# A change to a kernel

A Trainium2 kernel in raw Bass. Each change is traced through the code before it is run; then its result is given, and at the end why.

## The inputs

The reference program's inputs, by name, type and shape:

~~~text
L0_attn_z: float32 [4, 512, 128]
L0_attn_Wqkv: float32 [128, 384]
L0_attn_Wout: float32 [128, 128]
L0_ffn_centroids: float32 [8, 128]
L0_ffn_Wp: float32 [128, 128]
L0_ffn_bp: float32 [128]
L0_ffn_W1: float32 [8, 128, 512]
L0_ffn_b1: float32 [8, 512]
L0_ffn_W2: float32 [8, 512, 128]
L0_ffn_b2: float32 [8, 128]
L1_attn_Wq: float32 [128, 128]
L1_attn_bq: float32 [128]
L1_attn_Wk: float32 [128, 8]
L1_attn_bk: float32 [8]
L1_attn_Wv: float32 [128, 8]
L1_attn_bv: float32 [8]
L1_attn_Wo: float32 [128, 128]
L1_attn_bo: float32 [128]
L1_ffn_w_gate: float32 [352, 128]
L1_ffn_w_up: float32 [352, 128]
L1_ffn_w_down: float32 [128, 352]
~~~

## The kernel

This version passes the check below. Parts that the changes do not touch are left out, as marked.

~~~python
from contextlib import ExitStack
import concourse.bass as bass
import numpy as np
from concourse import mybir
F32 = mybir.dt.float32
BF16 = mybir.dt.bfloat16
F32R = mybir.dt.float32r
I32 = mybir.dt.int32
ALU = mybir.AluOpType
ACT = mybir.ActivationFunctionType
AX = mybir.AxisListType
P = 128
B, T, D = 4, 512, 128
NB = T // P
NT = B * NB
H, DK = 16, 8
HG = 4
G = H // HG
VW = 32
E, F, FC = 8, 512, 4
HALVES = 2
TH = NT // HALVES
NTL = 2 * TH + E - 1
XG, YB = 4, 3
I = 352
BLK = 16
TERMS = 6
SR = TERMS * DK
# ... lines 29 to 35 left out
ST_BANK = (4, 5)
O_BANK = 6
M_BANK = 7
S_UNITS = [(3, (0, 1)), (3, (2, 3)), (2, (0, 1)), (2, (2, 3)), (1, (0, 1, 2, 3)), (0, (0, 1, 2, 3))]
NS = len(S_UNITS)
KB_AT = {0: (0, 512), 1: (512, 384), 3: (896, 128), 2: (1024, 256)}
PW = 1280
NV = 2 * HG + HG // 2
ALONE = 2 * NS
def attention_order(layer):
    first = [("LN", 0, 0, 0), ("NORM", 0, 0, 0), ("XT", 0, 0, 0), ("Q", 0, 0, 0)]
    first += [("QS", 0, 0, 0), ("QH", 0, 0, 0)] * layer + [("K", 0, 0, 0), ("QM", 0, 0, 0)]
    first += [("KS", 0, 0, 0), ("KH", 0, 0, 0)] * layer + [("KM", 0, 0, 0), ("SPLITQ", 0, 0, 0), ("SPLITK", 0, 0, 0)]
    first += [("V", 0, 0, 0), ("LN", 1, 0, 0), ("NORM", 1, 0, 0)] + [("LOADA", 0, g, 0) for g in range(2)]
    steps = []
    for s in range(B + 2):
# ... lines 52 to 63 stand in the diff
            }[g]
            def scores(*units):
                return [("S", s, g, u) for u in units if s < B]
# ... lines 67 to 74 left out
            ahead = [("LOADA", s + (g + 2) // G, (g + 2) % G), ("LOADB", s - 1 + (g + 2) // G, (g + 2) % G)]
            if s == 0:
                ahead = ahead[:1] + [("LOADB", 0, g - 2)] * (g >= 2)
# ... lines 78 to 86 stand in the diff
    rounds = []
    last = HALVES * NTL
    for k in range(-2, last + 1):
        o = []
        for hf in range(HALVES):
            if k + 2 == hf * NTL:
                o += [("XG", hf * NTL + n, 0, 0) for n in range(XG)]
# ... lines 94 to 106 left out
LONE = 6
def fp4_order():
# ... lines 109 to 114 left out
    def rest(m):
# ... lines 116 to 137 left out
def merged(one, two):
    at = [((i + 0.5) / len(one), 0, i) for i in range(len(one))] + [((i + 0.5) / len(two), 1, i) for i in range(len(two))]
    return [(one, two)[w][i] for _, w, i in sorted(at)]
def network_order():
    def of(stage, steps):
        return [(stage, *step) for step in steps]
    def upto(steps, mark):
        at = steps.index(mark)
        return steps[:at], steps[at:]
    def setup(*names):
        return [("SETUP", n, 0, 0, 0) for n in names]
    (first0, steps0), (first1, steps1) = attention_order(0), attention_order(1)
# ... lines 150 to 176 stand in the diff
        put(8 + m * 5 // 8, pairs("SCAT", 2, m, 8 + m * 5 // 8))
        put(13 + m * 3 // 4, pairs("SCAT", 3, m, 13 + m * 3 // 4))
    for m, step in enumerate(quant):
        with_round[16 + 2 * m] += step
    at = NTL + 3
# ... lines 182 to 186 left out
    for m, step in enumerate(first1[:turn]):
# ... lines 188 to 202 left out
    beside, rest = upto(of("F", fp4_order()), ("F", "GU", LONE // NB, LONE % NB, 0))
    return o + merged(of("A1", steps1[B] + steps1[B + 1]), beside) + rest
def network(nc, z, wqkv, wout, cent, wp, bp, w1, b1, w2, b2, wq, bq, wk, bk, wv, bv, wo, bo,
            wg, wu, wd, rope_q, rope_k, pick, out):
    ctx = ExitStack()
    with ctx:
        def sb(name, shape, dt=F32):
            return ctx.enter_context(nc.sbuf_tensor(name, shape, dt))
        def sem(name):
            return ctx.enter_context(nc.semaphore(name))
        ps = ctx.enter_context(nc.psum_tensor("ps", [P, 8, 512], F32))
        misc = ps[:, M_BANK, :]
# ... lines 215 to 243 left out
        xnT = sb("xnT", [P, T])
        q32 = sb("q32", [P, 4, T])
        rot, rotk = q32[:, 0:2, :], q32[0:SR, 2:4, :]
        part = sb("part", [P, 2, 3, T], BF16)
        stA_all = sb("stA", [P, 2, 2 * HG, T], BF16)
        stA = stA_all[0:KR]
        stB = sb("stB", [KR, 2, 2 * HG, T], BF16)
        fill = sb("fill", [3, T], BF16)
# ... lines 252 to 258 stand in the diff
        oT = sb("oT", [P, T])
        rec = sb("rec", [P, NB, HG])
        on_all = sb("on_all", [P, 2, T])
        on, onT = on_all[:, 0, :].rearrange("p (n d) -> p n d", n=NB), on_all[:, 1, :]
        vraw1 = sb("vraw1", [P, 2, NB, DK])
        kA = sb("kA", [KR, B, T], BF16)
        w_hi = sb("w_hi", [P, E, F], F32R)
        w_lo = sb("w_lo", [P, E, F], F32R)
        w2_sb = sb("w2_sb", [P, E, FC, D])
        b1r = sb("b1r", [P, F], F32R)
# ... lines 269 to 289 left out
        rank = sb("rank", [P, NB, E])
# ... lines 291 to 295 left out
        pos = sb("pos", [P, 2, NB])
# ... lines 297 to 305 left out
        hT = pT0[:, 2 * F:4 * F].rearrange("p (s c) -> p s c", s=2)
        xg = pT0[:, 4 * F:4 * F + XG * P].rearrange("p (s c) -> p s c", s=XG)
        yb = pT0[:, 4 * F + XG * P:4 * F + (XG + YB) * P].rearrange("p (s c) -> p s c", s=YB)
# ... lines 309 to 315 stand in the diff
        wdT = sb("wdT", [P, 3, D])
        qs = sb("qs", [P, 3, 2, 48])
        w2f = w2_sb[:].rearrange("p e c n -> p (e c n)")
# ... lines 319 to 329 left out
        xs_d = [nc.dram_tensor(f"pairs_scratch{hf}", [NTL * P, D], F32).ap() for hf in range(HALVES)]
        ys_d = [nc.dram_tensor(f"outs_scratch{hf}", [NTL * P, D], F32).ap() for hf in range(HALVES)]
        dmx = nc.dram_tensor("max_scratch", [B, G, 3, HG, T], BF16).ap()
        ld_e = sem("ld_e")
        ld_f = sem("ld_f")
        ld_b = sem("ld_b")
        ld_we = sem("ld_we")
        scat = sem("scat")
# ... lines 338 to 345 stand in the diff
        cleared = sem("cleared")
        ld_w0 = sem("ld_w0")
        ld_w1 = sem("ld_w1")
        made = sem("made")
        made_w = sem("made_w")
        dve_seq = sem("dve_seq")
        pool_seq = sem("pool_seq")
        out_done = sem("out_done")
        cnt = {"dve": 0, "pool": 0}
        def link(eng, ins):
            which, s = ("dve", dve_seq) if eng is nc.vector else ("pool", pool_seq)
            cnt[which] += 1
            ins.then_inc(s, 1)
            eng.wait_ge(s, cnt[which])
        N = {n: sem(n) for n in ("stat", "norm", "rstd", "xt")}
        both = ("xnT q k v qhi khi qrest krest qmid kmid split vraw va store "
                "sc maxd mt negm mpart mstore st ex pv oTs ot on ont onTs wo xdone").split()
        rotary = "qs ks qf kf qsum ksum kacc kparts rotq rotk bias".split()
        A = []
        for layer in range(2):
            A.append({n: sem(f"{n}_{layer}") for n in both + rotary * layer})
        loads = {n: [sem(f"{n}{g}") for g in range(G)] for n in ("loadA", "loadB", "mload")}
        STORES = (6, 3)
        NLA = (2, 1)
        def loaded(layer, b):
            return 16 * (NLA[0] * B * layer + NLA[layer] * (b + 1))
        def attention_sync(sp, layer, name, b, g, u):
            a = A[layer]
            i = b * G + g
            hs = slice(g * HG, (g + 1) * HG)
            if name == "SPLITQ":
                sp.wait_ge(a["split"], b + 1 if layer else 2 * b + 1)
                sp.dma_start(dst[b, 0, 0:3].rearrange("g p t -> p g t"), part[:, 0, 0:3, :]).then_inc(a["store"], 16)
                sp.dma_start(dst[b, 0, 3:5].rearrange("g p t -> p g t"), part[:, 0, 0:2, :]).then_inc(a["store"], 16)
                sp.dma_start(dst[b, 0, 5], part[:, 0, 0, :]).then_inc(a["store"], 16)
            elif name == "SPLITK":
                if layer == 0:
                    sp.wait_ge(a["split"], 2 * b + 2)
                    for g0, g1, w in ((0, 3, 0), (3, 5, 1), (5, 6, 2)):
                        sp.dma_start(dst[b, 1, g0:g1].rearrange("g p t -> p g t"),
                                     part[:, 1, w:w + 1, :].broadcast_to([P, g1 - g0, T])).then_inc(a["store"], 16)
            elif name in ("LOADA", "LOADB"):
                st, ld, used, per = (stA, "loadA", "sc", NS) if name == "LOADA" else (stB, "loadB", "st", NV)
                ws = slice((g % 2) * HG, (g % 2 + 1) * HG)
                if name == "LOADA" and i == 0 and layer == 0:
                    sp.wait_ge(cleared, 3)
# ... lines 392 to 395 left out
                elif layer:
                    sp.wait_ge(A[0][used], (B * G - 1 + i) * per)
                if name == "LOADB" and i == 0 and layer == 0:
                    sp.wait_ge(ld_fill, 16)
                for c in range(NLA[layer]):
                    sp.dma_start(st[0:SR, c, ws, :],
                                 dst[b, c].rearrange("g (d h) t -> (g d) h t", h=H)[:, hs, :]).then_inc(loads[ld][g], 16)
                if name == "LOADB":
                    sp.wait_ge(a["mstore"], 16 * (i + 1))
# ... lines 405 to 411 stand in the diff
            a = A[layer]
            i = b * G + g
            if name == "S":
                qb, heads = S_UNITS[u]
                n = i * NS + u
                if u == 0:
                    pe.wait_ge(cleared, 3)
# ... lines 419 to 422 left out
                if alone and n:
                    pe.wait_ge(a["maxd"], n)
                elif layer and n == ALONE + 1:
                    pe.wait_ge(M["ge"], HALVES * NTL)
                elif n >= 2:
                    pe.wait_ge(a["maxd"], n - 1)
# ... lines 429 to 439 left out
                last.then_inc(a["sc"], 1)
# ... lines 441 to 520 left out
            elif name == "WO":
# ... lines 522 to 526 left out
                last.then_inc(a["wo"], 1)
# ... lines 528 to 536 left out
        def attention_scalar(act, layer, name, b, g, u):
            a = A[layer]
            i = b * G + g
            if name == "ST":
                n = i * NV + u
                if u == 0 and i >= 2:
                    act.wait_ge(a["pv"], i - 1)
                if n == 0 and layer:
                    act.wait_ge(M["y"], HALVES * NTL)
                    for r in range(YB):
                        act.wait_ge(st_y[r], 16 * uses(HALVES - 1, r, YB))
                act.wait_ge(a["st"], n + 1)
                src, dst_ = ps[:, ST_BANK[n % 2], :], powers(g, u)
                if u >= 2 * HG:
                    src = src.rearrange("p (h c) -> p h c", h=2)
# ... lines 552 to 562 stand in the diff
                    act.wait_ge(a["v"], b)
                act.activation(xnT[:], misc[:], ACT.Copy).then_inc(a["xnT"], 1)
            elif name in ("Q", "K") and layer == 0:
# ... lines 566 to 568 left out
                act.activation(part[:, "QK".index(name), 0, :], misc[:], ACT.Copy).then_inc(a[name.lower() + "hi"], 1)
            elif name in ("QH", "KH"):
# ... lines 571 to 576 left out
                elif layer:
                    act.wait_ge(A[0]["store"], 16 * STORES[0] * B)
                act.activation(part[0:m, c, 0, :], q32[0:m, 2 * c, :], ACT.Copy).then_inc(a[name[0].lower() + "hi"], 1)
            elif name in ("QM", "KM"):
                c, m = "QK".index(name[0]), (P, SR)[layer and name == "KM"]
                act.wait_ge(a[name[0].lower() + "rest"], b + 1)
                act.activation(part[0:m, c, 1, :], rest_of(layer, c)[0:m], ACT.Copy).then_inc(a[name[0].lower() + "mid"], 1)
            elif name == "V" and layer == 0:
# ... lines 585 to 587 left out
                act.activation(vraw[:, b % 2].rearrange("p n d -> p (n d)"), misc[:], ACT.Copy).then_inc(a["vraw"], 1)
            elif name == "PV":
                act.wait_ge(a["pv"], i + 1)
# ... lines 591 to 609 left out
                nc.vector.tensor_tensor(rest_of(0, c), misc, part[:, c, 0, :], ALU.subtract).then_inc(a[name.lower() + "rest"], 1)
# ... lines 611 to 659 left out
                nc.vector.tensor_reduce(mx[:, g % 2, qb, heads[0]:heads[0] + nh], src, AX.X, ALU.max).then_inc(a["maxd"], 1)
# ... lines 661 to 669 left out
                nc.vector.tensor_tensor(lo, mrest[:], mid, ALU.subtract).then_inc(a["mpart"], 1)
# ... lines 671 to 688 left out
        def attention_gpsimd(pool, layer, name, b, g, u):
# ... lines 690 to 696 left out
                nc.gpsimd.tensor_tensor(part[:, c, 2, :], rest_of(0, c), part[:, c, 1, :], ALU.subtract).then_inc(a["split"], 1)
# ... lines 698 to 703 left out
            elif name in ("QH", "KH"):
                c, m = "QK".index(name[0]), (P, SR)[name == "KH"]
                pool.wait_ge(a[name[0].lower() + "hi"], b + 1)
                nc.gpsimd.tensor_tensor(rest_of(1, c)[0:m], q32[0:m, 2 * c, :], part[0:m, c, 0, :],
                                        ALU.subtract).then_inc(a[name[0].lower() + "rest"], 1)
            elif name in ("QM", "KM"):
                c, m = "QK".index(name[0]), (P, SR)[name == "KM"]
                pool.wait_ge(a[name[0].lower() + "mid"], b + 1)
                nc.gpsimd.tensor_tensor(part[0:m, c, 2, :], rest_of(1, c)[0:m], part[0:m, c, 1, :],
                                        ALU.subtract).then_inc(a["kparts" if c else "split"], 1)
            elif name == "VA":
                pool.wait_ge(a["vraw"], b + 1)
                if b:
                    pool.wait_ge(a["pv"], b * G)
                if layer:
                    pool.wait_ge(N["norm"], 2 * B * layer + b + 1)
                    xs = x[:, b * NB:(b + 1) * NB, :]
                    nc.gpsimd.tensor_tensor(xs, xs, bob[:].unsqueeze(1).broadcast_to([P, NB, D]), ALU.add).then_inc(a["bias"], 1)
# ... lines 722 to 724 left out
                    nc.gpsimd.tensor_copy(vA[:, :, 0, 0:DK], vraw1[:, b % 2]).then_inc(a["va"], 1)
        def setup_sync(sp, name, c):
            if name == "LOAD":
# ... lines 728 to 738 stand in the diff
                sp.dma_start(w_lo[:, c, :].bitcast(F32), w1i[c]).then_inc(ld_we, 16)
                if c < E - 2:
                    sp.dma_start(w2_sb[:, c], w2[c].rearrange("(c p) n -> p c n", p=P)).then_inc(ld_we, 16)
            elif name == "LOADX":
                sp.wait_ge(ld_e, 32)
                sp.wait_ge(scat, 16 * 2 * TH)
                sp.wait_ge(N["xt"], B + 2)
                for e in range(E - 2, E):
                    sp.dma_start(w2_sb[:, e], w2[e].rearrange("(c p) n -> p c n", p=P)).then_inc(ld_e, 16)
            elif name == "LOADF":
                sp.wait_ge(A[0]["pv"], B * G)
                for c_, w in ((0, wg), (1, wu)):
                    sp.dma_start(w_in[:, c_, 0:2, :], w[0:2 * P, :].rearrange("(r p) k -> p r k", p=P)).then_inc(ld_f, 16)
                    sp.dma_start(w_in[0:I - 2 * P, c_, 2, :], w[2 * P:I, :]).then_inc(ld_f, 16)
                sp.dma_start(w_dn, wd).then_inc(ld_f, 16)
# ... lines 754 to 760 stand in the diff
                    last = pe.matmul(misc[0:n, k:k + 1], rows[0:1, row, 0:n], ones[0:1, 0:1], start=True, stop=True)
# ... lines 762 to 768 stand in the diff
                pe.matmul(misc[:, 0:E], ones[:], cpT2[:], start=True, stop=True).then_inc(bank, 1)
            elif name == "TW":
                pe.wait_ge(setup["su_wq"], c + 1)
                take(setup["su_took"], 4 + c)
# ... lines 773 to 799 left out
        def setup_vector(dve, name, c):
            v, took, bank = nc.vector, setup["su_took"], setup["su_bank"]
            if name == "CLEAR":
                v.memset(stA[:, 1].rearrange("p h t -> p (h t)"), 0.0).then_inc(cleared, 1)
            elif name == "QKCOLS":
                dve.wait_ge(ld_w0, 32)
                for n, w in ((0, wqp[0]), (1, wkp)):
                    v.tensor_copy(w[:].rearrange("p (d h) -> p d h", h=H),
                                  wqkv_sb[:, n * D:(n + 1) * D].rearrange("p (h d) -> p d h", h=H)).then_inc(made_w, 1)
# ... lines 809 to 814 left out
            elif name == "BROWS":
                dve.wait_ge(ld_b, 16 * 5)
                dve.wait_ge(made, MADE)
                dve.wait_ge(cleared, 3)
                link(v, v.tensor_scalar(row32i[:], row32i[:], 31, None, ALU.bitwise_and))
                link(v, v.tensor_copy(row32[:], row32i[:]))
                for r, raw in ((b1r, on_all[:, 0, :]), (b2r, on_all[:, 1, 0:D])):
                    link(v, v.memset(r[:].bitcast(F32), 0.0))
                    link(v, v.tensor_copy(r[0:E], raw[0:E]))
# ... lines 824 to 842 stand in the diff
                dve.wait_ge(bank, 2)
                link(v, v.tensor_copy(cpT[:], misc[:, 0:E]))
                v.tensor_tensor(cpT2[:], cpT[:], cpT[:], ALU.mult).then_inc(took, 1)
# ... lines 846 to 849 left out
            elif name == "QW":
                w = (w_in[:, 0].rearrange("p r k -> p (r k)"), w_in[:, 1].rearrange("p r k -> p (r k)"), w_dn)[c]
                m = w.shape[1]
                sc, inv = (qs[:, 0, k, 0:m // BLK] for k in range(2))
                if c == 0:
                    dve.wait_ge(ld_f, 16 * 5)
                    dve.wait_ge(A[0]["pv"], B * G)
                link(v, block_scales(w, m, sc, inv))
                link(v, binades(w, m, inv, tmp_w))
            elif name == "QV":
                w = (w_in[:, 0].rearrange("p r k -> p (r k)"), w_in[:, 1].rearrange("p r k -> p (r k)"), w_dn)[c]
                m = w.shape[1]
                sc = qs[:, 0, 0, 0:m // BLK]
                link(v, on_grid(v, m, tmp_w))
                scaled(v, m, w, sc, tmp_w).then_inc(setup["su_wq"], 1)
                dve.wait_ge(setup["su_wq"], c + 1)
# ... lines 866 to 872 left out
        def setup_rows_vector(dve):
            v = nc.vector
            dve.wait_ge(ld_w1, 16 * 12)
            w3 = wq1[:].rearrange("p (h d) -> p d h", h=H)
            half_d = DK // 2
# ... lines 878 to 882 left out
            v.tensor_copy(ks3[:, :, 0:half_d], wkv1[:, 0:1, half_d:].broadcast_to([P, TERMS, half_d]))
            v.tensor_copy(ks3[:, :, half_d:], wkv1[:, 0:1, 0:half_d].broadcast_to([P, TERMS, half_d]))
            b3 = rows[0:1, 1, :].rearrange("o (h d) -> o d h", h=H)
            v.tensor_copy(rows[0:1, 2, :].rearrange("o (d h) -> o d h", h=H), b3)
            v.tensor_copy(rows[0:1, 3, 0:D // 2].rearrange("o (d h) -> o d h", h=H), b3[:, half_d:, :])
            v.tensor_copy(rows[0:1, 3, D // 2:].rearrange("o (d h) -> o d h", h=H), b3[:, 0:half_d, :])
            k5, k6 = (rows[0:1, r, 0:SR].rearrange("o (g d) -> o g d", d=DK) for r in (5, 6))
# ... lines 890 to 898 stand in the diff
                pool.wait_ge(made, 7)
                nc.gpsimd.memset(vA[:, :, :, DK], 1.0).then_inc(made, 1)
                nc.gpsimd.memset(kA[:], 1.0).then_inc(made, 1)
                nc.gpsimd.iota(order8[:], pattern=[[-1, E]], base=E, channel_multiplier=0,
                               allow_small_or_imprecise_dtypes=True).then_inc(made, 1)
                nc.gpsimd.memset(onesb[:], 1.0).then_inc(made, 1)
                link(nc.gpsimd, nc.gpsimd.memset(earlier[:], 1.0))
                nc.gpsimd.affine_select(earlier[:], earlier[:], compare_op=ALU.is_ge, fill=0.0, base=-1,
                                        pattern=[[1, P]], channel_multiplier=-1).then_inc(made, 1)
                link(nc.gpsimd, nc.gpsimd.memset(lower8[:], 1.0))
                nc.gpsimd.affine_select(lower8[:], lower8[:], compare_op=ALU.is_ge, fill=0.0, base=-1,
                                        pattern=[[1, E], [-1, E]], channel_multiplier=0).then_inc(made, 1)
                nc.gpsimd.iota(fulls[:], pattern=[[P, E]], base=0, channel_multiplier=0,
                               allow_small_or_imprecise_dtypes=True).then_inc(made, 1)
                nc.gpsimd.iota(slots[:], pattern=[[1, NTL]], base=0, channel_multiplier=0,
                               allow_small_or_imprecise_dtypes=True).then_inc(made, 1)
                nc.gpsimd.iota(row32i[:], pattern=[[0, 1]], base=0, channel_multiplier=1).then_inc(made, 1)
# ... lines 916 to 922 stand in the diff
            if name == "LN":
                dve.wait_ge(*ready)
                if n:
# ... lines 926 to 946 left out
        def experts_sync(sp, name, n, *_):
            if name == "XG":
                hf, r = n // NTL, n % XG
                if n % NTL == 0:
                    sp.wait_ge(scat, 16 * 2 * TH * (hf + 1))
# ... lines 952 to 960 left out
        def experts_tensor(pe, take, name, b, e, f):
# ... lines 962 to 989 left out
            elif name == "REG":
                hf, k = n // NTL, n % NTL
# ... lines 992 to 1001 left out
            elif name == "H":
                hf, k = n // NTL, n % NTL
# ... lines 1004 to 1016 left out
                pe.matmul(bank, hot[:, hf, k:k + 1].broadcast_to([P, P]), b1r[:], start=False, stop=True).then_inc(M["h"], 1)
            elif name == "HT":
                pe.wait_ge(M["ge"], n + 1)
                if n:
                    pe.wait_ge(M["hT"], n)
                for c in range(FC):
                    last = pe.transpose(ps[:, ST_BANK[0], c * P:(c + 1) * P], h_sb[:, n % 2, c * P:(c + 1) * P], ident[:])
                last.then_inc(M["ht"], 1)
            elif name == "Y":
                hf, k = n // NTL, n % NTL
                pe.wait_ge(M["hT"], n + 1)
                if n:
                    pe.wait_ge(M["yb"], n)
                else:
                    pe.wait_ge(ld_e, 64)
                o = made_out
                w2e = w2_sb[:].rearrange("p e c d -> p (e c d)")
                for c in range(FC):
                    pe.matmul(o, hT[:, n % 2, c * P:(c + 1) * P], w2e[:, bass.ds(tiles[n] + c * D, D)],
                              start=(c == 0), stop=False)
                pe.matmul(o, hot[:, hf, k:k + 1].broadcast_to([P, P]), b2r[:], start=False, stop=True).then_inc(M["y"], 1)
        turned, made_out = ps[:, O_BANK, 0:P], ps[:, ST_BANK[1], 0:P]
        def experts_scalar(act, name, b, e, f):
# ... lines 1040 to 1049 stand in the diff
                if b:
# ... lines 1051 to 1057 stand in the diff
                if n >= 2:
                    act.wait_ge(M["ht"], n - 1)
                act.activation(h_sb[:, n % 2, :], ps[:, S_BANK[1] + n % 2, :], ACT.Gelu).then_inc(M["ge"], 1)
            elif name == "HT":
                act.wait_ge(M["ht"], n + 1)
                if n >= 2:
                    act.wait_ge(M["y"], n - 1)
                act.activation(hT[:, n % 2, :], ps[:, ST_BANK[0], :], ACT.Copy).then_inc(M["hT"], 1)
            elif name == "Y":
# ... lines 1067 to 1069 left out
                act.activation(yb[:, n % YB, :], made_out, ACT.Copy).then_inc(M["yb"], 1)
        def experts_vector(dve, name, b, e, f):
            v = nc.vector
            n = b
            if name in ("LN", "NORM"):
                if name == "NORM":
                    if b >= 2:
                        dve.wait_ge(A[0]["va"], b + 1)
                norm_vector(dve, B + b, name, b, (A[0]["xdone"], b + 1), xe[b // 2][:, b % 2 * NB:(b % 2 + 1) * NB, :])
# ... lines 1079 to 1086 stand in the diff
                mine = slice(b % 2 * NB, (b % 2 + 1) * NB)
                v.tensor_tensor(counted[:], chosen[:, 0, mine], chosen[:, 1, mine], ALU.add).then_inc(M["cnt"], 1)
            elif name == "RANK":
                dve.wait_ge(M["rank"], b + 1)
                link(v, v.tensor_copy(rank[:], misc[:, 0:NB * E].rearrange("p (t e) -> p t e", e=E)))
                v.tensor_reduce(e8[:, 2], misc[:, NB * E:2 * NB * E].rearrange("p (t e) -> p e t", e=E),
                                AX.X, ALU.add).then_inc(M["rkd"], 1)
            elif name == "POS":
                place_vector(dve, b)
            elif name == "XTT":
                dve.wait_ge(M["xtt"], n + 1)
# ... lines 1098 to 1100 left out
                v.tensor_tensor(x_lo[:, n % 2, :], turned, x_hi[:, n % 2, :].bitcast(F32),
                                ALU.subtract).then_inc(M["xsplit"], 1)
            elif name == "COMB":
# ... lines 1104 to 1111 left out
                ins.then_inc(M["acc"], 1)
        def place_vector(dve, b):
            v = nc.vector
            hf, second = b // 2, b % 2
            eee, tee, each = [P, E, E], [P, NB, E], [P, NTL, 2 * E]
            count, full, more, base, step, end = (e8[:, k] for k in (0, 1, 2, 3, 4, 5))
# ... lines 1118 to 1161 left out
            ins.then_inc(M["pos"], 1)
        def route_vector(dve, b, part):
            v = nc.vector
            eight = [P, NB, E]
            def each(ap):
                return ap.unsqueeze(2).broadcast_to(eight)
            def same(ap):
                return ap.unsqueeze(1).broadcast_to(eight)
            ss, rs, sc, xs, omx, m_, s_, w_ = (r1[:, k, :] for k in range(8))
# ... lines 1171 to 1197 stand in the diff
                link(v, v.tensor_tensor(b8, b8, same(order8[:]), ALU.mult))
                link(v, v.tensor_reduce(m_, b8, AX.X, ALU.max))
                link(v, v.tensor_tensor(oh, b8, each(m_), ALU.is_equal))
                if k == 0:
                    link(v, v.scalar_tensor_tensor(a8, oh, 1e30, a8, ALU.mult, ALU.add))
# ... lines 1203 to 1209 stand in the diff
                link(v, v.reciprocal(w_, s_))
                link(v, v.tensor_tensor(two[:, 1], two[:, 0], w_.unsqueeze(2).broadcast_to([P, NB, 2]), ALU.mult))
                for k in range(2):
                    link(v, v.tensor_copy(share[:, k, b * NB:(b + 1) * NB], two[:, 1, :, 1 - k]))
        def experts_gpsimd(pool, name, b, e, f):
            g_ = nc.gpsimd
            if name == "LN":
                norm_gpsimd(pool, B + b)
            elif name == "SQ":
                pool.wait_ge(M["xhT"], b + 1)
                g_.tensor_tensor(sq, xhT, xhT, ALU.mult).then_inc(M["sq"], 1)
            elif name == "R0":
                pool.wait_ge(M["r_b"], 2 * b + 1)
                g_.tensor_tensor(r1[:, 1, :], r1[:, 0, :], half[:, 0:NB], ALU.pow).then_inc(M["roots"], 1)
            elif name == "R3":
                pool.wait_ge(M["r_b"], 2 * b + 2)
                g_.tensor_tensor(two[:, 3], two[:, 2], phalf[:].rearrange("p (t k) -> p t k", t=NB), ALU.pow).then_inc(M["roots"], 1)
            elif name in ("SCAT", "GATH"):
                t, k = e // 2, e % 2
                hf, row = b // 2, b % 2 * NB + t
                if f:
                    pool.wait_ge(M["xtt"], f)
                at = bass.IndirectOffsetOnAxis(ap=pos_i[:, b, k, t:t + 1], axis=0)
# ... lines 1233 to 1239 stand in the diff
                        for r in range(YB):
                            pool.wait_ge(st_y[r], 16 * uses(hf, r, YB))
                        if hf:
                            pool.wait_ge(M["y"], HALVES * NTL)
                            pool.wait_ge(M["acc"], TH)
                        else:
                            pool.wait_ge(A[0]["wo"], B)
                            pool.wait_ge(scat, 16 * 2 * NT)
                    g_.indirect_dma_start(yg[hf][k][:, row, :], None, ys_d[hf], at).then_inc(ld_yg[b % 2], 16)
# ... lines 1249 to 1256 left out
        def fp4_tensor(pe, take, name, b, t, u):
# ... lines 1258 to 1264 left out
            elif name == "GU":
                if t == 0:
                    pe.wait_ge(R["xnT"], b + 1)
# ... lines 1268 to 1334 left out
        def fp4_vector(dve, name, b, t, u):
# ... lines 1336 to 1339 left out
            elif name == "QX":
# ... lines 1341 to 1343 left out
                sc, inv = (qs[:, 0, k, 0:T // BLK] for k in range(2))
# ... lines 1345 to 1357 left out
            elif name == "QH":
# ... lines 1359 to 1363 left out
                sc, inv = (qs[:, 1 + m % 2, k, 0:2 * I // BLK] for k in range(2))
# ... lines 1365 to 1390 left out
        def _(sp):
# ... lines 1392 to 1397 left out
            sp.dma_start(wq1[:], wq).then_inc(ld_w1, 16)
            sp.dma_start(wkv1[:, 0, :], wk).then_inc(ld_w1, 16)
            sp.dma_start(wkv1[:, 1, :], wv).then_inc(ld_w1, 16)
            sp.dma_start(wo_sb[1][:], wo).then_inc(ld_w1, 16)
            sp.dma_start(rq[:], rope_q.rearrange("c p t -> p c t")).then_inc(ld_w1, 16)
            sp.dma_start(rk[:], rope_k.rearrange("c p t -> p c t")).then_inc(ld_w1, 16)
            sp.dma_start(pick_sb[:], pick).then_inc(ld_w1, 16)
            sp.dma_start(rows[0:1, 0, :], bp.rearrange("(o d) -> o d", o=1)).then_inc(ld_w1, 16)
            sp.dma_start(rows[0:1, 1, :], bq.rearrange("(o d) -> o d", o=1)).then_inc(ld_w1, 16)
            sp.dma_start(rows[0:1, 4, 0:DK], bk.rearrange("(o d) -> o d", o=1)).then_inc(ld_w1, 16)
            sp.dma_start(bvb[:], bv.partition_broadcast(P)).then_inc(ld_w1, 16)
            sp.dma_start(bob[:], bo.partition_broadcast(P)).then_inc(ld_w1, 16)
            sp.dma_start(wp_sb[:], wp).then_inc(ld_e, 16)
            sp.dma_start(cent_sb[:], cent).then_inc(ld_e, 16)
            for r in (0, 32):
                sp.dma_start(on_all[r:r + E, 0, :], b1).then_inc(ld_b, 16)
                sp.dma_start(on_all[r:r + E, 1, 0:D], b2).then_inc(ld_b, 16)
            sp.dma_start(w1i, w1).then_inc(ld_b, 16)
            for stage, *step in order:
                if stage in ("A0", "A1"):
                    attention_sync(sp, int(stage[1]), *step)
                elif stage == "SETUP":
                    setup_sync(sp, *step[:2])
                elif stage == "M":
                    experts_sync(sp, *step)
            ov = out.rearrange("b (n p) d -> p b n d", p=P)
            for b in range(B):
# ... lines 1425 to 1431 stand in the diff
            pe.wait_ge(made, 3)
            free = [None]
            def take(s, value):
# ... lines 1435 to 1437 left out
            for stage, *step in order:
# ... lines 1439 to 1442 left out
                elif stage == "M":
                    experts_tensor(pe, take, *step)
                else:
                    fp4_tensor(pe, take, *step)
        @block.scalar
        def _(act):
# ... lines 1449 to 1454 stand in the diff
                    fp4_scalar(act, *step)
        @block.vector
        def _(dve):
            nc.vector.memset(stA[:, 0].rearrange("p h t -> p (h t)"), 0.0).then_inc(cleared, 1)
            nc.vector.memset(ones[:], 1.0).then_inc(made_w, 1)
            for stage, *step in order:
# ... lines 1461 to 1469 left out
        def _(pool):
# ... lines 1471 to 1474 left out
            for m, step, mul in ((mask_qk, -1, 1), (mask_kq, 1, -1)):
                link(nc.gpsimd, nc.gpsimd.memset(m[:], 0.0))
                nc.gpsimd.affine_select(m[:], m[:], compare_op=ALU.is_ge, fill=NEG, base=0,
                                        pattern=[[step, P]], channel_multiplier=mul).then_inc(made, 1)
            nc.gpsimd.memset(half[:], -0.5).then_inc(made, 1)
            nc.gpsimd.memset(phalf[:], 0.5).then_inc(made, 1)
            nc.gpsimd.memset(fill[:], 1.0).then_inc(made, 1)
            pool.wait_ge(made, 6)
            for stage, *step in order:
# ... lines 1484 to 1490 stand in the diff
                    fp4_gpsimd(pool, *step)
MADE = 16
# ... lines 1493 to 1495 left out
def shape_constants():
    pos = np.arange(T, dtype=np.float32)
# ... lines 1498 to 1521 left out
~~~

## The check

Each version is built for the chip and then run in the instruction-level simulator with its race detector on. The run must end, and the outputs must be finite and agree with the reference within bounds. A version can fail by a data race, a semaphore race, a deadlock, NaN or inf, wrong values, a read of memory that it has not written, or a refusal by the build. The simulator fills memory that was never written with NaN and refuses most reads of bytes that still belong to an earlier tile. The race detector takes semaphore waits and drains, with what follows from them, as order. Queue order serves between TensorE's matmuls and transposes, except in the row-tile case below; on another engine it does not order a compute instruction's write after an earlier compute instruction's read, whatever the distance. It also counts as data races, when nothing orders them, two engines on one PSUM bank and 32-partition quadrant, reads included; two matmuls from different row tiles of one tiling mode into one bank and quadrant; and two Pool instructions in which different Q7 cores both read or both write the same 16 partitions, the cores being counted from each operand's start partition. A wait on an engine's compute instruction covers its earlier compute instructions. Most reads of SBUF or PSUM bytes last written under another tensor's name are refused, padding included.

## Change 1, to the kernel above

~~~diff
--- before.py
+++ after.py
@@ -52,12 +52,13 @@
         o = []
         for g in range(G):
             turned = [("QS", s + 1, 0), ("QH", s + 1, 0)] * layer, [("KS", s + 1, 0), ("KH", s + 1, 0)] * layer
+            keys, ont = [("K", s + 1, 0), ("QM", s + 1, 0)], [("ONT", s - 2, 0)]
+            late = [keys, ont, turned[1]] if layer else [ont, keys, [("WO", s - 2, 0)]]
             misc = {
                 0: [[("MP", s - 1, 3)], [("MT", s - 1, 3), ("PV", s - 2, 3), ("VA", s - 1, 0)], [("XT", s + 1, 0)],
                     [("OT", s - 2, 3)], [("Q", s + 1, 0)], turned[0]],
-                1: [[("MP", s, 0)], [("MT", s, 0), ("PV", s - 1, 0)], [("K", s + 1, 0), ("QM", s + 1, 0)], [("ONT", s - 2, 0)],
-                    turned[1], [("OT", s - 1, 0), ("KM", s + 1, 0)]],
-                2: [[("MP", s, 1)], [("MT", s, 1), ("PV", s - 1, 1), ("SPLITQ", s + 1, 0), ("SPLITK", s + 1, 0)], [("WO", s - 2, 0)], [("LN", s + 2, 0)],
+                1: [[("MP", s, 0)], [("MT", s, 0), ("PV", s - 1, 0)], *late, [("OT", s - 1, 0), ("KM", s + 1, 0)]],
+                2: [[("MP", s, 1)], [("MT", s, 1), ("PV", s - 1, 1), ("SPLITQ", s + 1, 0), ("SPLITK", s + 1, 0)], [("WO", s - 2, 0)] * layer, [("LN", s + 2, 0)],
                     [("OT", s - 1, 1)], []],
                 3: [[("MP", s, 2)], [("MT", s, 2), ("PV", s - 1, 2)], [("V", s + 1, 0)], [("NORM", s + 2, 0)],
                     [("OT", s - 1, 2)], []],
@@ -78,9 +79,9 @@
             o += [(n, b, k, 0) for n, b, k in ahead if b < B]
         steps.append(o)
     return first, steps
-ROUTING = [("LN", "NORM"), ("XT",), ("XH", "SQ"), ("DOT", "R0"), ("R1",), ("R2",), ("R3",), ("R4",)]
+ROUTING = ["LN", "NORM", "XT", "XH", "SQ", "DOT", "R0", "R1", "RA", "RB", "R2", "R3", "R4", "CNT", "RANK", "POS"]
 def routing_order(b):
-    return [(n, b, 0, 0) for names in ROUTING for n in names] + [(n, b, 0, 0) for n in ("CNT", "RANK", "POS")]
+    return [(n, b, 0, 0) for n in ROUTING]
 def pairs(name, b, n, tile=0):
     return (name, b, n, tile)
 def experts_order():
@@ -150,27 +151,29 @@
     o = of("A0", first0[:1]) + setup("QKCOLS") + of("A0", first0[1:2]) + setup("CLEAR")
     before, after = upto(of("A0", first0[2:]), ("A0", "LN", 1, 0, 0))
     o += before + setup("ROWS", "COLS", "CENT", "CENTP", "CENTT", "CNORM") + after + setup("ONES", "LOAD")
-    o += of("A0", steps0[0]) + setup("BROWS") + merged(of("A0", steps0[1]), [("SETUP", "LOADE", e, 0, 0) for e in range(E)]) + of("A0", steps0[2]) + setup("FILL")
+    o += of("A0", steps0[0]) + setup("BROWS") + merged(of("A0", steps0[1]), [("SETUP", "LOADE", e, 0, 0) for e in range(E)])
     def flat(lists):
         return [step for r in lists for step in r]
     route = [of("M", routing_order(b)) for b in range(B)]
     scatter, gather = ([[("M", *pairs(n, b, m)) for m in range(2 * NB)] for b in range(B)] for n in ("SCAT", "GATH"))
     weights = [("SETUP", "WS", e, 0, 0) for e in range(E)]
-    late = 3 * len(steps0[B - 1]) // 4
-    o += merged(of("A0", steps0[B - 1][:late]), route[0])
-    o += merged(of("A0", steps0[B - 1][late:]), route[1][:3] + scatter[0][:3])
+    zeros = [("SETUP", "FILL", n, 0, 0) for n in range(HALVES * NTL)]
+    first, rest = upto(of("A0", steps0[2]), ("A0", "WO", 0, 0, 0))
+    o += merged(first, zeros[:NTL]) + rest[:1]
+    last, rest3 = upto(of("A0", steps0[3]), ("A0", "S", 3, 3, 0))
+    o += merged(merged(rest[1:] + last, route[0]), merged(weights, zeros[NTL:]))
+    o += merged(rest3, route[1][:3] + scatter[0][:2])
     late = 3 * len(steps0[B]) // 4
-    o += merged(merged(of("A0", steps0[B][:late]), weights[:6]), merged(route[1][3:], scatter[0][3:]))
-    o += merged(of("A0", steps0[B][late:]), route[2][:3] + scatter[1][:3] + weights[6:])
-    o += merged(of("A0", steps0[B + 1]), scatter[1][3:]) + setup("LOADX", "LOADF")
+    o += merged(of("A0", steps0[B][:late]), merged(route[1][3:], scatter[0][2:]))
+    o += merged(of("A0", steps0[B][late:]) + of("A0", steps0[B + 1]), route[2][:3] + scatter[1]) + setup("LOADX", "LOADF")
     rounds = [of("M", r) for r in experts_order()]
     quant = [[("SETUP", n, c, 0, 0)] for c in range(3) for n in ("QW", "QV", "TW")]
     with_round = {r: [] for r in range(len(rounds))}
     def put(r, *steps):
         with_round[r] += of("M", steps)
-    for r, names in enumerate((("XH", "SQ"), ("DOT",), ("R0",), ("R1",), ("R2", "R3"), ("R4",), ("CNT", "RANK"), ("POS",))):
+    for r, names in enumerate((("XH", "SQ"), ("DOT",), ("R0",), ("R1", "RA", "RB"), ("R2", "R3"), ("R4",), ("CNT", "RANK"), ("POS",))):
         put(r, *((n, 2, 0, 0) for n in names))
-    for r, names in ((0, ("LN",)), (1, ("NORM",)), (2, ("XT",)), (3, ("XH", "SQ")), (5, ("DOT",)), (6, ("R0",)), (8, ("R1",)),
+    for r, names in ((0, ("LN",)), (1, ("NORM",)), (2, ("XT",)), (3, ("XH", "SQ")), (5, ("DOT",)), (6, ("R0",)), (8, ("R1", "RA", "RB")),
                      (9, ("R2", "R3")), (10, ("R4", "CNT")), (11, ("RANK",)), (12, ("POS",))):
         put(r, *((n, 3, 0, 0) for n in names))
     for m in range(2 * NB):
@@ -252,7 +255,7 @@
         mx = sb("mx", [P, 2, NB, HG])
         mrest = sb("mrest", [P, NB, HG])
         mpart = sb("mpart", [P, 2, NB, 3, HG], BF16)
-        mrow = sb("mrow", [3 * HG, T], BF16)
+        mrow = sb("mrow", [32 + 3 * HG, T], BF16)
         pT = sb("pT", [P, 2, HG, PW])
         vraw = sb("vraw", [P, 2, NB, D])
         vA = sb("vA", [P, NB, H, VW])
@@ -309,7 +312,7 @@
         w2_late = w2_sb[:, E - 2:E].rearrange("p e c n -> p (e c) n")
         xe = (w2_late, vraw[:].rearrange("p s n d -> p (s n) d"))
         yg = ((xe[1], on_all[:].rearrange("p s (n d) -> p (s n) d", n=NB)), (xe[1], w2_late))
-        xhT, sq, xmT = q32[:, 0, :], q32[:, 1, :], q32[:, 3, :]
+        xhT, sq, xmT = q32[:, 2, :], q32[:, 3, :], q32[:, 3, :]
         w_in = pT[:, 1, 2, 0:6 * D].rearrange("p (c r k) -> p c r k", c=2, r=3)
         w_dn = pT[:, 1, 3, 0:I]
         wguT = sb("wguT", [P, 2, I])
@@ -338,8 +341,8 @@
         ld_xg = [sem(f"ld_xg{r}") for r in range(XG)]
         st_y = [sem(f"st_y{r}") for r in range(YB)]
         ld_yg = [sem(f"ld_yg{t}") for t in range(TH // NB)]
-        setup = {n: sem(n) for n in ("su_rows", "su_cent", "su_bank", "su_took", "su_wq",)}
-        M = {n: sem(n + "_m") for n in "xsplit wsplit xnT xh xhT sq dot roots r_a r_b cnt rank rkd pos xtt h ge ht hT y yb acc".split()}
+        setup = {n: sem(n) for n in ("su_cent", "su_bank", "su_took", "su_wq",)}
+        M = {n: sem(n + "_m") for n in "xsplit wsplit wupper xnT xh xhT sq dot roots r_a r_b cnt rank rkd pos xtt h ge ht hT y yb acc".split()}
         R = {n: sem(n + "_r") for n in "xs xq hb xnT gu si hh hq ht hqT dn done".split()}
         ld_x = [sem(f"ld_x{b}") for b in range(B)]
         ld_fill = sem("ld_fill")
@@ -405,7 +408,7 @@
                     sp.dma_start(st[MR:MR + 3, 0, ws, :], dmx[b, g]).then_inc(loads["mload"][g], 16)
             elif name == "MT":
                 sp.wait_ge(a["negm"], i + 1)
-                sp.dma_start(dmx[b, g].rearrange("c h t -> (c h) t"), mrow[:]).then_inc(a["mstore"], 16)
+                sp.dma_start(dmx[b, g].rearrange("c h t -> (c h) t"), mrow[32 * (g % 2):32 * (g % 2) + 3 * HG, :]).then_inc(a["mstore"], 16)
         def score_pair(layer, n):
             return S_BANK[0 if layer and n <= ALONE else n % 2]
         def attention_tensor(pe, take, layer, name, b, g, u):
@@ -552,11 +555,11 @@
                 act.activation(dst_, src, ACT.Exp, scale=SCALE).then_inc(a["ex"], 1)
             elif name == "MT":
                 act.wait_ge(a["mt"], i + 1)
-                if i:
-                    act.wait_ge(a["mstore"], 16 * i)
+                if i >= 2:
+                    act.wait_ge(a["mstore"], 16 * (i - 1))
                 elif layer:
-                    act.wait_ge(A[0]["mstore"], 16 * B * G)
-                act.activation(mrow[:], misc[0:3 * HG, :], ACT.Copy).then_inc(a["negm"], 1)
+                    act.wait_ge(A[0]["mstore"], 16 * (B * G - 1 + i))
+                act.activation(mrow[32 * (g % 2):32 * (g % 2) + 3 * HG, :], misc[0:3 * HG, :], ACT.Copy).then_inc(a["negm"], 1)
             elif name == "XT":
                 act.wait_ge(N["xt"], 2 * B * layer + b + 1)
                 if b:
@@ -728,11 +731,11 @@
                 sp.wait_ge(cleared, 3)
                 sp.dma_start(stB[MR:MR + 3, 1], fill[:].unsqueeze(1).broadcast_to([3, 2 * HG, T])).then_inc(ld_fill, 16)
             elif name == "FILL":
-                sp.wait_ge(cleared, 4)
-                sp.wait_ge(ld_fill, 16)
-                for hf in range(HALVES):
-                    sp.dma_start(xs_d[hf].rearrange("(p n) d -> p n d", p=P // 2),
-                                 b1r[P // 2:P, 0:D].bitcast(F32).unsqueeze(1).broadcast_to([P // 2, 2 * NTL, D])).then_inc(ld_fill, 16)
+                if c == 0:
+                    sp.wait_ge(cleared, 4)
+                    sp.wait_ge(ld_fill, 16)
+                sp.dma_start(xs_d[c // NTL][c % NTL * P:(c % NTL + 1) * P, :].rearrange("(p n) d -> p n d", p=P // 2),
+                             b1r[P // 2:P, 0:D].bitcast(F32).unsqueeze(1).broadcast_to([P // 2, 2, D])).then_inc(ld_fill, 16)
             elif name == "LOADE":
                 if c == 0:
                     sp.wait_ge(ld_b, 16 * 5)
@@ -754,7 +757,7 @@
         def setup_tensor(pe, take, name, c):
             bank = setup["su_bank"]
             if name == "COLS":
-                pe.wait_ge(setup["su_rows"], 1)
+                pe.wait_ge(setup["su_cent"], 1)
                 pe.wait_ge(made_w, 3)
                 take(setup["su_took"], 1)
                 for k, (row, n) in enumerate(((0, P), (2, P), (3, P), (5, SR), (6, SR))):
@@ -762,7 +765,7 @@
                 last.then_inc(bank, 1)
             elif name == "CENTT":
                 take(setup["su_took"], 2)
-                pe.wait_ge(setup["su_cent"], 3)
+                pe.wait_ge(setup["su_cent"], 4)
                 pe.transpose(misc[:, 0:E], csq[:], ident[0:E, 0:E]).then_inc(bank, 1)
             elif name == "CNORM":
                 take(setup["su_took"], 3)
@@ -824,19 +827,13 @@
                     link(v, v.tensor_copy(r[32:32 + E], raw[32:32 + E]))
                     ins = v.tensor_tensor(r[32:32 + E], raw[32:32 + E], r[32:32 + E].bitcast(F32), ALU.subtract)
                     ins.then_inc(cleared, 1)
-            elif name == "WS":
-                if c == 0:
-                    dve.wait_ge(ld_we, 16 * (2 * E - 2))
-                link(v, v.tensor_copy(w_hi[:, c, :], w_lo[:, c, :].bitcast(F32)))
-                v.tensor_tensor(w_lo[:, c, :], w_lo[:, c, :].bitcast(F32), w_hi[:, c, :].bitcast(F32),
-                                ALU.subtract).then_inc(M["wsplit"], 1)
             elif name == "CENT":
                 dve.wait_ge(ld_e, 16 * 2)
                 link(v, v.tensor_tensor(csq[:], cent_sb[:], cent_sb[:], ALU.mult))
                 link(v, v.reduce_sum(cs[:, 0:1], csq[:], AX.X))
                 v.tensor_scalar(cs[:, 1:2], cs[:, 0:1], EPS_BALL ** 2, None, ALU.max).then_inc(setup["su_cent"], 1)
             elif name == "CENTP":
-                dve.wait_ge(setup["su_cent"], 2)
+                dve.wait_ge(setup["su_cent"], 3)
                 link(v, v.tensor_scalar(cs[:, 3:4], cs[:, 2:3], MAX_NORM, 1.0, ALU.mult, ALU.min))
                 v.tensor_scalar(csq[:], cent_sb[:], cs[:, 3:4], None, ALU.mult).then_inc(setup["su_cent"], 1)
             elif name == "CENTT":
@@ -890,9 +887,18 @@
             bk_ = rows[0:1, 4:5, 0:DK]
             v.tensor_copy(k5, bk_.broadcast_to([1, TERMS, DK]))
             v.tensor_copy(k6[:, :, 0:half_d], bk_[:, :, half_d:].broadcast_to([1, TERMS, half_d]))
-            v.tensor_copy(k6[:, :, half_d:], bk_[:, :, 0:half_d].broadcast_to([1, TERMS, half_d])).then_inc(setup["su_rows"], 1)
-        def setup_gpsimd(pool, name):
-            if name == "CLEAR":
+            v.tensor_copy(k6[:, :, half_d:], bk_[:, :, 0:half_d].broadcast_to([1, TERMS, half_d])).then_inc(setup["su_cent"], 1)
+        def setup_scalar(act, name, c):
+            if name == "WS":
+                if c == 0:
+                    act.wait_ge(ld_we, 16 * (2 * E - 2))
+                act.activation(w_hi[:, c, :], w_lo[:, c, :].bitcast(F32), ACT.Copy).then_inc(M["wupper"], 1)
+        def setup_gpsimd(pool, name, c):
+            if name == "WS":
+                pool.wait_ge(M["wupper"], c + 1)
+                nc.gpsimd.tensor_tensor(w_lo[:, c, :], w_lo[:, c, :].bitcast(F32), w_hi[:, c, :].bitcast(F32),
+                                        ALU.subtract).then_inc(M["wsplit"], 1)
+            elif name == "CLEAR":
                 nc.gpsimd.memset(stB[:].rearrange("p c h t -> p (c h t)"), 0.0).then_inc(cleared, 1)
             elif name == "ONES":
                 nc.gpsimd.memset(vA[:].rearrange("p n h c -> p (n h c)"), 0.0).then_inc(made, 1)
@@ -916,7 +922,7 @@
                 pool.wait_ge(made, MADE)
             if name != "CENT":
                 return
-            pool.wait_ge(setup["su_cent"], 1)
+            pool.wait_ge(setup["su_cent"], 2)
             nc.gpsimd.tensor_tensor(cs[:, 2:3], cs[:, 1:2], half[0:E, 0:1], ALU.pow).then_inc(setup["su_cent"], 1)
         def norm_vector(dve, n, name, b, ready, to=None):
             xs = x[:, b * NB:(b + 1) * NB, :]
@@ -1040,10 +1046,8 @@
             n = b
             if name == "XT":
                 act.wait_ge(N["xt"], B + b + 1)
-                if b == 0:
-                    act.wait_ge(A[0]["split"], 2 * B)
-                else:
-                    act.wait_ge(M["xh"], b)
+                if b:
+                    act.wait_ge(M["dot"], b)
                 act.activation(xmT, misc, ACT.Copy).then_inc(M["xnT"], 1)
             elif name == "XH":
                 act.wait_ge(M["xh"], b + 1)
@@ -1051,7 +1055,6 @@
                     act.wait_ge(M["dot"], b)
                 else:
                     act.wait_ge(setup["su_took"], 1)
-                    act.wait_ge(A[0]["split"], 2 * B)
                 act.activation(xhT, misc, ACT.Identity, bias=cols[:, 0:1]).then_inc(M["xhT"], 1)
             elif name == "H":
                 act.wait_ge(M["h"], n + 1)
@@ -1079,8 +1082,8 @@
             elif name == "DOT":
                 dve.wait_ge(M["dot"], b + 1)
                 v.tensor_copy(rt[:, :, 0:E + 1], misc[:, 0:64].rearrange("p (t c) -> p t c", t=NB)[:, :, 0:E + 1]).then_inc(M["r_a"], 1)
-            elif name in ("R0", "R1", "R2", "R3", "R4"):
-                route_vector(dve, b, int(name[1]))
+            elif name in ("R0", "R1", "RA", "RB", "R2", "R3", "R4"):
+                route_vector(dve, b, name[1])
             elif name == "CNT":
                 if b:
                     dve.wait_ge(M["rank"], b)
@@ -1171,27 +1174,30 @@
             d8, a8, b8, c8 = (r8[:, k] for k in range(4))
             oh1, oh2 = (chosen[:, k, b % 2 * NB:(b % 2 + 1) * NB] for k in range(2))
             dve.wait_ge(M["r_a"], b + 1)
-            if part == 0:
+            if part == "0":
                 v.tensor_scalar(ss, rt[:, :, E], EPS_BALL ** 2, None, ALU.max).then_inc(M["r_b"], 1)
-            elif part == 1:
+            elif part == "1":
                 dve.wait_ge(M["roots"], 2 * b + 1)
                 link(v, v.tensor_scalar(sc, rs, MAX_NORM, 1.0, ALU.mult, ALU.min))
                 link(v, v.tensor_tensor(xs, rt[:, :, E], sc, ALU.mult))
                 link(v, v.tensor_tensor(xs, xs, sc, ALU.mult))
                 link(v, v.tensor_scalar(xs, xs, CLIP, None, ALU.min))
                 link(v, v.tensor_scalar(omx, xs, -1.0, 1.0, ALU.mult, ALU.add))
+            elif part == "A":
                 link(v, v.tensor_tensor(d8, rt[:, :, 0:E], each(sc), ALU.mult))
                 link(v, v.tensor_tensor(a8, same(cn[:, 0, :]), each(xs), ALU.add))
                 link(v, v.scalar_tensor_tensor(a8, d8, -2.0, a8, ALU.mult, ALU.add))
                 link(v, v.tensor_scalar(a8, a8, 0.0, None, ALU.max))
+            elif part == "B":
                 link(v, v.tensor_tensor(b8, same(cn[:, 1, :]), each(omx), ALU.mult))
                 link(v, v.tensor_scalar(b8, b8, EPS_BALL, None, ALU.add))
                 link(v, v.reciprocal(c8, b8))
                 link(v, v.tensor_tensor(a8, a8, c8, ALU.mult))
                 link(v, v.tensor_scalar(a8, a8, 2.0, 1.0, ALU.mult, ALU.add))
                 link(v, v.tensor_scalar(a8, a8, 1.0 + EPS_BALL, None, ALU.max))
-            elif part in (2, 3):
-                k, oh = part - 2, (oh1, oh2)[part - 2]
+            elif part in ("2", "3"):
+                k = int(part) - 2
+                oh = (oh1, oh2)[k]
                 mn = two[:, 0, :, k]
                 link(v, v.tensor_reduce(mn, a8, AX.X, ALU.min))
                 link(v, v.tensor_tensor(b8, a8, each(mn), ALU.is_equal))
@@ -1203,7 +1209,7 @@
                 if k == 1:
                     link(v, v.tensor_scalar(two[:, 1], two[:, 0], -1.0, None, ALU.add))
                     v.scalar_tensor_tensor(two[:, 2], two[:, 0], 1.0, two[:, 1], ALU.add, ALU.mult).then_inc(M["r_b"], 1)
-            elif part == 4:
+            elif part == "4":
                 dve.wait_ge(M["roots"], 2 * b + 2)
                 link(v, v.tensor_tensor(two[:, 0], two[:, 0], two[:, 3], ALU.add))
                 link(v, v.tensor_tensor(s_, two[:, 0, :, 0], two[:, 0, :, 1], ALU.add))
@@ -1233,7 +1239,7 @@
                 if name == "SCAT":
                     if e == 0:
                         pool.wait_ge(M["pos"], b + 1)
-                        pool.wait_ge(ld_fill, 16 * (1 + HALVES))
+                        pool.wait_ge(ld_fill, 16 * (1 + HALVES * NTL))
                     g_.indirect_dma_start(xs_d[hf], at, xe[hf][:, row, :], None).then_inc(scat, 16)
                 else:
                     if e == 0 and b % 2 == 0:
@@ -1425,7 +1431,7 @@
                 sp.wait_ge(R["done"], (b + 1) * (NB // 2))
                 sp.dma_start(ov[:, b], x[:, b * NB:(b + 1) * NB, :]).then_inc(out_done, 16)
             sp.wait_ge(out_done, 16 * B)
-            for landed, n in ((ld_w0, 2), (ld_w1, 12), (ld_f, 5), (ld_e, 4), (ld_b, 5), (ld_fill, 1 + HALVES)):
+            for landed, n in ((ld_w0, 2), (ld_w1, 12), (ld_f, 5), (ld_e, 4), (ld_b, 5), (ld_fill, 1 + HALVES * NTL)):
                 sp.wait_ge(landed, 16 * n)
         @block.tensor
         def _(pe):
@@ -1449,6 +1455,8 @@
             for stage, *step in order:
                 if stage in ("A0", "A1"):
                     attention_scalar(act, int(stage[1]), *step)
+                elif stage == "SETUP":
+                    setup_scalar(act, *step[:2])
                 elif stage == "M":
                     experts_scalar(act, *step)
                 elif stage == "F":
@@ -1484,7 +1492,7 @@
                 if stage in ("A0", "A1"):
                     attention_gpsimd(pool, int(stage[1]), *step)
                 elif stage == "SETUP":
-                    setup_gpsimd(pool, step[0])
+                    setup_gpsimd(pool, *step[:2])
                 elif stage == "M":
                     experts_gpsimd(pool, *step)
                 elif stage == "F":
~~~

### Trace

1. Hunks in order.
- attention_order: layer 0 runs ONT, K/QM, WO in slot g=1; WO leaves g=2. Layer 1 keeps K, ONT, turned.
- ROUTING becomes a flat list; R1 splits into R1, RA, RB.
- network_order: FILL becomes 46 steps; WS, routes and scatters move.
- `mrow` grows from 12 to 44 partitions.
- xhT moves to q32[:,2] and sq to q32[:,3], beside xmT.
- su_rows is folded into su_cent; wupper is added.
- MT's store reads half g%2 of mrow, and ACT's mstore wait loosens by one store.
- FILL is cut into one DMA per tile, with ld_fill totals to match.
- COLS, CENTT, CENTP and Pool's CENT get new su_cent values.
- WS goes from DVE to ACT plus Pool.
- XT and XH drop `split` waits; XT waits for dot.
- Route parts become strings; the ACT and Pool dispatch pass setup steps.

2. su_cent values. ROWS comes before CENT in the setup tuple, and both increments are DVE's. ROWS gives 1, CENT gives 2, Pool waits 2 and gives 3, CENTP waits 3 and gives 4, and CENTT waits 4. Could COLS's wait for 1 be met by CENT's increment alone? Both come from DVE, whose queue is strict FIFO, with ROWS first. The chain after that is linear, so it closes.

3. FILL. NTL = 2*8+8-1 = 23, so there are 46 tiles. Tile c writes rows c%23*128 to +128 of xs_d[c//23]: first c=0 gives half 0 rows 0..127, c=22 gives rows 2816..2943, c=23 starts half 1, and c=45 ends it. Viewed `(p n) d` with p=64, the destination is [64, 2, D] and the source is b1r[64:128] broadcast over 2. Shapes agree. ld_fill ends at 16*(1+46)=752, the value that SCAT waits for. The earlier waits for 16 on SP (LOADB i=0, FILL c=0) precede the tile stores in SP's order. Nothing wrong remains here.

4. WS. ACT waits ld_we at 16*14=224 before c=0; all of LOADE is merged into steps0[1], ahead of WS. ACT writes w_hi[:,c] and increments wupper; Pool waits c+1, subtracts into w_lo and increments wsplit. Operands are SBUF, which both engines may access. wsplit c+1 implies wupper c+1, so a reader waiting on wsplit also has w_hi.

5. Route split. RA and RB run after R1 on DVE, and each statement is a `link`, which waits on dve_seq. `int(part)-2` gives k=0,1 for "2","3". Each part keeps its r_a wait. Roots values 2b+1 and 2b+2 are unchanged.

6. q32 aliases. XT(b) writes xmT = q32[:,3]; XH's activation waits M["xh"] b+1, and SQ waits xhT before writing q32[:,3]. The next XT waits M["dot"] at b, the product which reads sq and xhT. This order holds provided that the unprinted XH matmul consumes xmT before xh. The removed `split` waits protected q32 from layer 0's `rest_of(0, c)`, whose definition is left out; no conclusion can be drawn from them.

7. WO's move. In layer 0, ONT(s-2) now comes before WO(s-2) in the same g=1 list, so producer precedes consumer. `upto` marks: WO(0) is in steps0[2]; S(3,3,0) is in steps0[3]. PE's `take` of misc follows the list order, so no cycle shows in the printed lines.

8. mrow placement. ACT writes rows 0..11 for even g and 32..43 for odd g, from misc[0:12]. Start partitions are 0 and 32, and 44 rows suffice. G=4 makes i%2 = g%2, so reuse distance is two.

9. mstore, traced. ACT: `if i >= 2: act.wait_ge(a["mstore"], 16 * (i - 1))`. SP: `sp.wait_ge(a["negm"], i + 1)` then the store `.then_inc(a["mstore"], 16)`.
- i=0: no wait; store 0 is issued after negm 1.
- i=1: no wait in layer 0; store 1 is issued after negm 2.
- i=2: ACT waits for 16, meaning store 0, before rewriting rows 0..11.
Can stores 0 and 1 be in flight together? negm 2 needs only mt and ACT, no longer mstore 16. Before the change ACT's MT for i=1 waited for 16, so only one store was ever outstanding.

10. Does an SP wait sit between stores 0 and 1? Step (s,g) puts MT for index i-1 into its misc list (`1: [... ("MT", s, 0)`, `2: ... ("MT", s, 1)`), and `o += [(n, b, k, 0) for n, b, k in ahead if b < B]` ends the step. In step (0,1) MT 0 is issued and no LOADB is ahead (`* (g >= 2)`). In step (0,2) MT 1 is issued, then LOADB(0,0), which waits mstore 16*(0+1)=16. So store 1 precedes the first SP wait on store 0.
A middle step: (1,1), index 5, issues MT 4, then LOADB(0,3), index 3, which waits 64. LOADB 2's wait for 48 in the step before covers stores up to 2 only, and store 3 was already issued by then. Stores 3 and 4 are thus outstanding together. The last LOADB has no newer store behind it.

11. What those waits prove. With stores 0 and 1 outstanding, mstore can rise to 32 and both ACT (i=2) and LOADB(0,0) wait for 16. The Trainium skill's DMA page says that completion is not FIFO per issuing engine, and that two DMAs in flight sharing one semaphore let the wait pass before the earlier one has landed; it asks for one semaphore per in-flight slot. Store 1's 16, or a mixture, can meet the wait for 16. LOADB(0,0) would then read dmx[0,0] before it has landed, and ACT's MT 2 could overwrite rows 0..11 under store 0. No printed line orders store 1 after store 0's completion.

12. Layer 1 edges: i=0 waits A[0] mstore 16*15=240, i=1 waits 256. Store 14 is the last even store, so the counts are meant correctly; only the shared counter is at fault.

13. Weighing. The other hunks close or rest on unseen lines; the q32 waits are a lesser possibility of a data race. The mstore fault arises at the first pair of stores in layer 0, well before routing. It is a wait which different increments can meet, with the data race on dmx and mrow as its consequence. The forecast is a semaphore race reported on mstore at MT/LOADB, ahead of any value error.

Verdict before the run: it fails with a semaphore race (chance of passing: 14 in 100).

### Result

The version failed with a semaphore race.

~~~text
SemaphoreRace: Activation (I-7342) waits for semaphore $189 mstore_0 >= 16, which can be met by SP (I-97) (incremented it to 16) and also by SP (I-102) (incremented it to 32): on hardware the wait may pass after either.
~~~

## Trying a fix

Step 11 found this: Activation's `mstore_0 >= 16` is the wait of MT 2, and SP's I-97 and I-102 are stores 0 and 1. A repair must order store 1 after store 0's landing. A wait in SP's MT does so for LOADB too.

~~~diff
--- before.py
+++ after.py
@@ -409,4 +409,6 @@
             elif name == "MT":
                 sp.wait_ge(a["negm"], i + 1)
+                if i:
+                    sp.wait_ge(a["mstore"], 16 * i)
                 sp.dma_start(dmx[b, g].rearrange("c h t -> (c h) t"), mrow[32 * (g % 2):32 * (g % 2) + 3 * HG, :]).then_inc(a["mstore"], 16)
         def score_pair(layer, n):
~~~

Store i is now issued only after stores 0 to i-1 have landed, so its increments follow those that MT i+1 on ACT and LOADB i-1 count. Both halves of `mrow` stay in use, as ACT's wait is unchanged. The new wait needs only an issued DMA, so it cannot deadlock, and it adds no semaphore. The main risk is a second fault behind this one, in the dropped `split` waits or the moved WS, FILL and routing steps. Chance of passing: 77 in 100.

The patched version passed the check.

The pass bears out the shared count as the only fault that the check reported, and that stores taken one at a time clear it. It says nothing of a chip. The fault is cured and ACT keeps both halves of `mrow`, but with more order than needed: stores i-1 and i touch different rows and need no order with a count each. The sentence before the patch that a repair must order store 1 after store 0's landing is thus too strong: a semaphore for each half of `mrow` would also separate the counts. That the message's SP instructions are stores 0 and 1 is inferred from 16 and 32.

## Why change 1 failed

By the Trainium skill's DMA page, DMA completion is not FIFO per issuing engine, and partial increments of two DMAs on one semaphore can together fill a count. Before the change ACT's MT waited for `16 * i`, so the next store could not be issued before the last had landed. On a chip the loosened wait could let ACT overwrite `mrow` under store 0, or `LOADB` read `dmx` too early (not run).

The trace in hindsight. Steps 9 to 11 decided it: the wait of 16 at i=2, stores 0 and 1 outstanding together on one counter, and SP's first wait on store 0 coming after store 1. The message shows the same 16 and 32. Step 12's 240 and 256 recount as 15 and 16 stores. Step 6 (the `split` waits and the XH matmul) rested on left-out lines, as it said; step 7's `take` order is likewise only partly printed. The patched version keeps the `q32` aliases without those waits, so its pass settles that doubt for the check alone. The trace named no certain second fault, and none showed.

To carry over. When a buffer is doubled and the wait on its store is loosened by one, check whether two DMA stores can now be in flight on one semaphore so that the wait can be met by either; if so, a semaphore for each slot, or a wait of each store for the one before it, cures it.
